# A change to a kernel

A Trainium2 kernel in Tile. Each change is traced through the code before it is run; then its result is given, and at the end why.

## The reference

~~~python
import numpy as np
import jax
import jax.numpy as jnp
def _softmax(x, axis=-1):
    return jax.nn.softmax(x, axis=axis)
def _gelu(x):
    return jax.nn.gelu(x, approximate=True)
def _silu(x):
    return jax.nn.silu(x)
def _sigmoid(x):
    return jax.nn.sigmoid(x)
def _layernorm(x, axis=-1, eps=1e-05):
    m = jnp.mean(x, axis=axis, keepdims=True)
    v = jnp.var(x, axis=axis, keepdims=True)
    return (x - m) / jnp.sqrt(v + eps)
def _scatter_add(tgt, idx, src, axis=0):
    return tgt.at[idx].add(src)
def _segment_sum(src, seg, n):
    return jax.ops.segment_sum(src, seg, n)
kernel_name = 'mk_cond_resid_d1_seqx_r2_26c2ff'
def setup_inputs(seed: int=0):
    np.random.seed(seed)
    _w = jnp.asarray
    def _rec_inputs():
        import jax
        import jax.numpy as jnp
        _rk = jax.random.key(seed)
        x = -0.000125 + 0.9999 * jax.random.normal(jax.random.fold_in(_rk, 1), (32, 512, 512), jnp.float32)
        _lenS = 512 - jax.random.randint(jax.random.fold_in(_rk, 7), (32,), 0, max(1, 512 // 4) + 1, jnp.int32)
        _lenS2 = 512 - jax.random.randint(jax.random.fold_in(_rk, 8), (32,), 0, max(1, 512 // 4) + 1, jnp.int32)
        cond_1024 = -0.00493535 + 1.00056 * jax.random.normal(jax.random.fold_in(_rk, 11), (32, 512), jnp.float32)
        return (x, cond_1024)
    x, cond_1024 = _rec_inputs()
    def _L0_cond_setup():
        import jax, jax.numpy as jnp
        import numpy as np
        import math
        N, T, D, H = (64, 256, 512, 512)
        def lstm_forward(x, h0, Wx, Wh, b):
            Hd = h0.shape[1]
            xW = jnp.einsum('ntd,dg->ntg', x, Wx) + b
            c0 = jnp.zeros_like(h0)
            def step(carry, xw_t):
                prev_h, prev_c = carry
                a = xw_t + prev_h @ Wh
                i = jax.nn.sigmoid(a[:, :Hd])
                f = jax.nn.sigmoid(a[:, Hd:2 * Hd])
                o = jax.nn.sigmoid(a[:, 2 * Hd:3 * Hd])
                g = jnp.tanh(a[:, 3 * Hd:])
                next_c = f * prev_c + i * g
                next_h = o * jnp.tanh(next_c)
                return ((next_h, next_c), next_h)
            (_, _), hs = jax.lax.scan(step, (h0, c0), jnp.swapaxes(xW, 0, 1))
            return jnp.swapaxes(hs, 0, 1)
        key = jax.random.key(seed)
        k1, k2, k3, k4 = jax.random.split(key, 4)
        x = jax.random.normal(k1, (N, T, D), dtype=jnp.float32)
        h0 = jax.random.normal(k2, (N, H), dtype=jnp.float32)
        Wx = jax.random.normal(k3, (D, 4 * H), dtype=jnp.float32) / math.sqrt(D)
        Wh = jax.random.normal(k4, (H, 4 * H), dtype=jnp.float32) / math.sqrt(H)
        b = jnp.zeros((4 * H,), dtype=jnp.float32)
        return {'x': x, 'h0': h0, 'Wx': Wx, 'Wh': Wh, 'b': b}
    _L0_cond_all = _L0_cond_setup()
    _L0_cond_in = {k: v for k, v in _L0_cond_all.items() if k in ('Wx', 'Wh', 'b')}
    del _L0_cond_all
    return {'x': x, 'cond_1024': cond_1024, 'L0_cond_Wx': _L0_cond_in['Wx'], 'L0_cond_Wh': _L0_cond_in['Wh'], 'L0_cond_b': _L0_cond_in['b']}
def reference(x, cond_1024, L0_cond_Wx, L0_cond_Wh, L0_cond_b):
    import jax
    import jax.numpy as jnp
    def _L0_cond_ref(x, h0, Wx, Wh, b):
        import jax, jax.numpy as jnp
        import numpy as np
        import math
        N, T, D, H = (64, 256, 512, 512)
        def lstm_forward(x, h0, Wx, Wh, b):
            Hd = h0.shape[1]
            xW = jnp.einsum('ntd,dg->ntg', x, Wx) + b
            c0 = jnp.zeros_like(h0)
            def step(carry, xw_t):
                prev_h, prev_c = carry
                a = xw_t + prev_h @ Wh
                i = jax.nn.sigmoid(a[:, :Hd])
                f = jax.nn.sigmoid(a[:, Hd:2 * Hd])
                o = jax.nn.sigmoid(a[:, 2 * Hd:3 * Hd])
                g = jnp.tanh(a[:, 3 * Hd:])
                next_c = f * prev_c + i * g
                next_h = o * jnp.tanh(next_c)
                return ((next_h, next_c), next_h)
            (_, _), hs = jax.lax.scan(step, (h0, c0), jnp.swapaxes(xW, 0, 1))
            return jnp.swapaxes(hs, 0, 1)
        return lstm_forward(x, h0, Wx, Wh, b)
    x = x + _L0_cond_ref(x, cond_1024, L0_cond_Wx, L0_cond_Wh, L0_cond_b)
    return x
_drawn_inputs = setup_inputs
def setup_inputs(seed=0):
    import zlib
    import numpy as np
    out = dict(_drawn_inputs(seed))
    spreads = {'L0_cond_b': (0.0, 0.1)}
    factors = {}
    for name, (base, spread) in spreads.items():
        noise = np.random.default_rng([zlib.crc32(name.encode()), seed]).standard_normal(out[name].shape)
        drawn = base * np.exp(spread * noise) if base else spread * noise
        out[name] = jnp.asarray(drawn.astype(out[name].dtype))
    for name, factor in factors.items():
        out[name] = (out[name] * factor).astype(out[name].dtype)
    return out
~~~

## The kernel

This version passes the check below.

~~~python
from contextlib import ExitStack
import concourse.bass as bass
import concourse.tile as tile
from concourse import mybir
from concourse._compat import with_exitstack
F32 = mybir.dt.float32
AF = mybir.ActivationFunctionType
PSUM = bass.MemoryType.PSUM
DRAM = bass.MemoryType.DRAM
P = 128
B = 32
T = 512
NJ = 4
G = 4
TC = 8
NCHUNK = T // TC
H = P // 2
W = G * P
HW = G * H
HEAD = 20
GS = 24
NG = 20
TAIL = T - HEAD - NG * GS
R = 20
TAU = (1, 0, 2)
NS = NG * R
KEPT = 5
PARKED = 14
SEEDED = (7, *range(11, T))
AHEAD = 28
STREAM0 = HEAD + GS - AHEAD
END = HEAD + GS * NG - AHEAD
SPLIT = END + 2
LATE = (454, 456, 458, 460, 462, 470, 471)
FIRST = 7
HEAD_PLAINS = ((14, 15), (6, 16), (5, 17), (18, 19), (8, 11), (12,), (13,), (10,), (9,))
HEAD_STREAM = (0, 0, 0, 0, 0, 0, 36, 36, 60, 60, 60, 60, 64, 60, 64, 60)
AHEAD_OF_CELL = {8: 4}
V_DIRECT = (0, 2, 6, 9, 18, 19)
V_FIRST = (1,)
V_NEXT = (3,)
V_STEPS = ((4, 5, 7), (8, 10), (11, 12, 13, 14), (15, 16, 17))
V_ROOMS = (0, 1, 2, 3, 4, 5, 2, 1, 3, 0, 4, 5, 3, 2)
U_SUMS = {6: {3: 1, 5: -1}, 7: {1: 1, 6: 1}, 8: {2: 1, 3: -1}, 9: {2: 1, 7: -1}, 10: {0: 1, 1: -1}, 11: {0: 1, 4: -1}}
U_OF = [
    {2: -1, 4: 1}, {5: 1}, {4: 1, 5: -1}, {2: 1}, {2: 1, 5: -1},
    {8: 1}, {6: 1}, {0: -1, 5: 1}, {0: 1}, {1: -1, 5: 1},
    {10: 1}, {2: 1}, {9: 1}, {7: 1}, {8: 1},
    {10: 1}, {0: -1, 7: 1}, {0: 1}, {11: 1}, {9: 1, 11: 1},
]
V_SUMS = {8: {0: 1, 4: 1}, 9: {3: 1, 7: 1}, 10: {5: 1, 8: -1}, 11: {6: 1, 8: -1}, 12: {6: 1, 9: 1}, 13: {5: 1, 9: -1}}
V_OF = [
    {1: 1}, {9: 1}, {3: 1}, {1: 1, 13: 1}, {13: 1},
    {5: 1, 7: -1}, {5: 1}, {12: 1}, {2: 1, 12: 1}, {6: 1},
    {6: 1, 7: 1}, {2: 1, 11: 1}, {11: 1}, {8: 1}, {4: -1, 6: 1},
    {4: -1, 5: 1}, {10: 1}, {1: 1, 10: 1}, {2: 1}, {0: 1},
]
W_SUMS = {
    20: {6: -1, 13: 1}, 21: {1: 1, 7: -1}, 22: {12: -1, 9: 1}, 23: {1: 1, 4: -1}, 24: {16: 1, 20: 1},
    25: {3: 1, 23: 1}, 26: {14: 1, 22: 1}, 27: {15: 1, 24: 1}, 28: {9: 1, 21: 1},
}
W_OF = [
    {27: 1}, {17: 1, 24: 1}, {8: 1, 28: -1}, {10: -1, 28: 1},
    {13: 1, 26: 1}, {6: 1, 25: 1}, {11: 1, 13: 1, 22: 1}, {6: 1, 5: 1, 23: 1},
    {19: -1, 26: 1, 27: 1}, {0: 1, 25: 1}, {18: -1, 8: 1, 21: -1}, {1: 1, 2: 1},
]
BIAS_OF = {1: "b3", 3: "b1-b3", 8: "b2+b3", 11: "b2-b0", 13: "b0", 17: "b1-b0"}
ROW = ((1, 0), (5, 0), (6, 1), (3, 1), (7, 2), (2, 2), (4, 3))
LEFT = {1: 0, 2: 1, 4: 2, 5: 3, 6: 4, 7: 5, 3: 6}
RIGHT = {1: 0, 5: 1, 3: 2, 6: 3, 2: 4, 7: 5, 4: 6}
FILL = 107.0
PROD = 4 * 108.0
PLAIN = 16 * 214.4
def cost_dve(cols):
    return 150 + 1.05 * cols
class Weighted:
    def __init__(self):
        self.exprs = {}
        for i, terms in W_SUMS.items():
            self.exprs[i] = dict(terms)
        for i, terms in enumerate(W_OF):
            self.exprs["out", i] = dict(terms)
        self.uses = {}
        for terms in self.exprs.values():
            for i in terms:
                self.uses[i] = self.uses.get(i, 0) + 1
@with_exitstack
def kernel_body(
    ctx: ExitStack,
    tc: tile.TileContext,
    x: bass.AP,
    xg: bass.AP,
    h0: bass.AP,
    wx: bass.AP,
    wh: bass.AP,
    bias: bass.AP,
    out: bass.AP,
):
    nc = tc.nc
    add, sub = nc.vector.tensor_add, nc.vector.tensor_sub
    const = ctx.enter_context(tc.tile_pool(name="const", bufs=1))
    work = ctx.enter_context(tc.tile_pool(name="work", bufs=1))
    dram = ctx.enter_context(tc.tile_pool(name="dram", bufs=1, space=DRAM))
    psum = ctx.enter_context(tc.tile_pool(name="psum", bufs=1, space=PSUM))
    xbank = [psum.tile([P, W], F32, name=f"xbank_{i}") for i in range(5)]
    bbank = psum.tile([P, W], F32, name="bbank")
    gbank = [psum.tile([P, W], F32, name=f"gbank_{i}") for i in range(2)]
    NC = 11
    r1 = const.tile([P, 8, 4, HW], F32, name="r1")
    cbuf = const.tile([P, NC, 4, HW], F32, name="cbuf")
    r2 = cbuf[:, 0:8]
    wh_sb = const.tile([P, NJ, NJ, W], F32, name="wh_sb")
    vring = const.tile([P, 3, 7, HW], F32, name="vring")
    ubuf = const.tile([P, 6, 7, P], F32, name="ubuf")
    xs0 = const.tile([P, 6, 8, P], F32, name="xs0")
    xs1 = r1[:, 0:6].rearrange("p a b c -> p (a b c)").rearrange("p (k s m) -> p k s m", k=6, s=8)
    xs = [xs0, xs1]
    xnat = const.tile([P, 3, TC, NJ, B], F32, name="xnat")
    seeds_own = const.tile([P, 2, W], F32, name="seeds_own")
    seeds = [r1[:, 6 + i // 2, i % 2 * 2 : i % 2 * 2 + 2].rearrange("p s c -> p (s c)") for i in range(4)]
    seeds += [seeds_own[:, i] for i in range(2)]
    bias_full = const.tile([P, W], F32, name="bias_full")
    xw = const.tile([P, 3, W], F32, name="xw")
    vdram = dram.tile([R + 3, P, 7, HW], F32, name="vdram")
    xwd = [dram.tile([6, P, NJ, W], F32, name=f"xwd_{i}") for i in range(2)]
    kept = dram.tile([HEAD - PARKED, P, W], F32, name="kept")
    spare = xnat[:, 2].rearrange("p t q b -> p (t q b)").rearrange("p (s c) -> p s c", s=4)
    def buf_of(i):
        return spare if i == NC else cbuf[:, i]
    def xslot(c):
        return 2 if c in (2, NCHUNK - 1) else c % 2
    def load_x(c, a=0, b=TC):
        nc.sync.dma_start(
            out=xnat[:, xslot(c), a:b].rearrange("p t q b -> p (t q b)"), in_=x[c][:, a * P : b * P]
        )
    def x_of(t):
        return xnat[:, xslot(t // TC), t % TC]
    x_early = seeds_own[:, 0].rearrange("p (t q b) -> p t q b", t=TC // 2, q=NJ)
    def x_plain(t):
        return x_early[:, t % 4] if T - 12 <= t < T - TC else x_of(t)
    late_weights = [False]
    late_r = xs0.rearrange("p k s m -> p k (s m)").rearrange("p k (s c) -> p k s c", s=4)
    def raw(blk):
        return (late_r if late_weights[0] and blk < 6 else r1)[:, blk]
    def plain_block(t, c, bank):
        ko, ki = divmod(c, 2)
        for j in range(NJ):
            w = raw(ko * 4 + j)
            dst = bank[j * B : (j + 1) * B]
            pieces = [(dst[:, 0:HW], w[:, 2 * ki + 1]), (dst[:, HW:W], w[:, 2 * ki])]
            for n, (d, m) in enumerate(pieces):
                nc.tensor.matmul(
                    d, x_of(t)[:, c], m, start=c == 0 and n == 0, stop=True, skip_group_check=True
                )
    def plain_part(t, c, q, n, bank):
        ko, ki = divmod(c, 2)
        a = q % 2 * P
        for j in range(NJ):
            nc.tensor.matmul(
                bank[j * B : (j + 1) * B, q * P : (q + n) * P],
                x_plain(t)[:, c],
                raw(ko * 4 + j)[:, 2 * ki + 1 - q // 2, a : a + n * P],
                start=c == 0 and q == 0,
                stop=True,
                skip_group_check=True,
            )
    def late_load(c, a, b):
        rows = wx[c].rearrange("p (j s c) -> p j s c", j=NJ, s=2)
        dst = late_r if a < 6 else r1
        return lambda: nc.sync.dma_start(
            out=dst[:, a:b, c % 2 * 2 : c % 2 * 2 + 2], in_=rows[:, a % 4 : a % 4 + b - a]
        )
    late_loads = [late_load(0, 0, 4), late_load(1, 0, 4), late_load(2, 4, 6), late_load(3, 4, 6)]
    late_loads += [lambda: nc.sync.dma_start(out=seeds_own[:, 0], in_=x[NCHUNK - 2][:, TC // 2 * P : TC * P])]
    late_loads += [late_load(2, 6, 8), late_load(3, 6, 8)]
    state = {}
    sring = [work.tile([P, 2, 4, H], F32, name=f"s_{i}") for i in range(2)]
    oring = [work.tile([P, 2, H], F32, name=f"o_{i}") for i in range(1)]
    prod = work.tile([P, 2, 2, H], F32, name="prod")
    tanh_c = work.tile([P, P], F32, name="tanh_c")
    hbuf = work.tile([P, P], F32, name="hbuf")
    htr = [work.tile([P, NJ, B], F32, name=f"ht_{i}") for i in range(2)]
    ocr = [work.tile([P, 2, NJ, B], F32, name=f"oc_{i}") for i in range(2)]
    x_last = vring[:, 0, 0, 0:P]
    h_init = htr[1]
    state["ht"] = h_init
    HALVES = [slice(0, H), slice(H, P)]
    PAIRS = [[xbank[0], xbank[1]], [gbank[0], gbank[1]]]
    def is_split(t):
        return t >= SPLIT
    def bank_of(t):
        if t < 9:
            g0, g1 = gbank
            return [g0, g1, xbank[3], xbank[4], xbank[0], g1, g0, g1, xbank[4]][t]
        return gbank[t % 2]
    def half_of(t, i):
        if is_split(t):
            return PAIRS[t % 2][i][:, 0:HW]
        return bank_of(t)[:, i * HW : (i + 1) * HW]
    def h_part(t):
        if is_split(t):
            order = [(i, k) for i, ks in ((0, (0, 1)), (1, (0,)), (0, (2, 3)), (1, (1, 2, 3))) for k in ks]
        else:
            order = [(None, k) for k in range(NJ)]
        for i, k in order:
            dst = bank_of(t) if i is None else half_of(t, i)
            for j in range(NJ):
                m = wh_sb[:, k, j] if i is None else wh_sb[:, k, j, i * HW : (i + 1) * HW]
                nc.tensor.matmul(
                    dst[j * B : (j + 1) * B], state["ht"][:, k], m, start=False, stop=True, skip_group_check=True
                )
    def cell(t):
        n, tt = divmod(t, TC)
        s, nxt = sring[t % 2], sring[(t + 1) % 2]
        o = oring[0]
        ht = htr[t % 2]
        by_gate = lambda a: a.rearrange("p (h g u) -> p h g u", g=G, u=H)
        for part in [(0,), (1,)] if is_split(t) else [(0, 1)]:
            i = slice(part[0], part[-1] + 1)
            units = slice(H * part[0], H * (part[-1] + 1))
            g = by_gate(half_of(t, part[0])) if is_split(t) else by_gate(bank_of(t))
            for n_, u in enumerate(part):
                nc.scalar.activation(s[:, u, 0:2], g[:, n_, 0:2], AF.Sigmoid)
                nc.scalar.activation(s[:, u, 2], g[:, n_, 3], AF.Tanh)
            nc.scalar.activation(o[:, i], g[:, :, 2], AF.Sigmoid)
            for u in part:
                nc.vector.tensor_mul(prod[:, u], s[:, u, 0:2], s[:, u, 2:4])
                add(nxt[:, u, 3], prod[:, u, 0], prod[:, u, 1])
            for u in part:
                nc.scalar.activation(tanh_c[:, HALVES[u]], nxt[:, u, 3], AF.Tanh)
            for u in part:
                nc.vector.tensor_mul(hbuf[:, HALVES[u]], o[:, u], tanh_c[:, HALVES[u]])
                if t < T - 1:
                    nc.vector.transpose(ht[:, 2 * u : 2 * u + 2].rearrange("p q b -> p (q b)"), hbuf[:, HALVES[u]])
            if t == T - 1:
                add(tanh_c[:, units], hbuf[:, units], x_last[:, units])
                nc.sync.dma_start(out=out[n][:, tt * P + units.start : tt * P + units.stop], in_=tanh_c[:, units])
        if t == T - 1:
            return
        state["ht"] = ht
        oc = ocr[t // 2 % 2]
        (nc.gpsimd if t < T - 8 else nc.vector).tensor_add(oc[:, tt % 2], x_of(t), ht)
        if tt % 2 == 1 or t == T - 2:
            m = tt % 2 + 1
            stores.append(
                lambda: nc.sync.dma_start(
                    out=out[n][:, (tt + 1 - m) * P : (tt + 1) * P],
                    in_=oc[:, 0:m].rearrange("p t q b -> p (t q b)"),
                )
            )
            if t == T - 2:
                stores.pop()()
    stores = []
    free_c = [*range(6), 8, 9, 10]
    last_x = []
    free_u = [2, 3, 4, 5, 0, 1]
    room = {"dve": 0.0}
    def take(pool):
        assert pool, "no buffer left"
        return pool.pop(0)
    def flat(a):
        return a.rearrange("p a b -> p (a b)")
    slots = {}
    class Group:
        def __init__(self, g):
            self.g = g
            self.w = Weighted()
            self.left = {i: dict(t) for i, t in self.w.exprs.items()}
            self.part = {}
            self.have = {}
            self.uses = dict(self.w.uses)
            self.users = {}
            for e, terms in self.w.exprs.items():
                for i in terms:
                    self.users.setdefault(i, []).append(e)
            self.u = {}
            self.u_uses = {}
            for terms in [*U_SUMS.values(), *U_OF]:
                for i in terms:
                    if i > 5:
                        self.u_uses[i] = self.u_uses.get(i, 0) + 1
            self.u_slot = {}
    groups = {}
    wqueue = []
    done_blocks = []
    def group(g):
        if g not in groups:
            groups[g] = Group(g)
        return groups[g]
    def c_of(i):
        return flat(buf_of(i))
    def ready(gr, src):
        for e in gr.users.get(src, ()):
            left = gr.left[e]
            avail = [i for i in left if i in gr.have]
            if e in gr.part or len(avail) >= 2:
                while avail:
                    if e not in gr.part:
                        a = next((i for i in avail if left[i] > 0), None)
                        if a is None or len(avail) < 2:
                            break
                        avail.remove(a)
                        b = avail.pop(0)
                        wqueue.append((gr, e, a, b, left.pop(b)))
                        left.pop(a)
                        gr.part[e] = True
                    else:
                        b = avail.pop(0)
                        wqueue.append((gr, e, None, b, left.pop(b)))
            if len(gr.w.exprs[e]) == 1:
                output(gr, e, gr.have[src], src)
    def output(gr, e, buf, src):
        done_blocks.append((gr, e[1], buf, src))
    def release(gr, i):
        gr.uses[i] -= 1
        if gr.uses[i] == 0:
            free_c.append(gr.have[i])
    def w_op():
        gr, e, a, b, sign = wqueue.pop(0)
        op = add if sign > 0 else sub
        bb = gr.have[b]
        if a is None:
            dst = src = gr.part[e]
        else:
            src = gr.have[a]
            if gr.uses[a] == 1:
                dst, gr.uses[a] = src, 0
            elif gr.uses[b] == 1:
                dst, gr.uses[b] = bb, 0
            else:
                dst = take(free_c)
            gr.part[e] = dst
            if gr.uses[a]:
                gr.uses[a] -= 1
        op(c_of(dst), c_of(src), c_of(bb))
        if gr.uses[b]:
            release(gr, b)
        room["dve"] -= cost_dve(1024)
        if not gr.left[e] and not any(q[0] is gr and q[1] == e for q in wqueue):
            if isinstance(e, tuple):
                output(gr, e, dst, None)
            else:
                gr.have[e] = dst
                ready(gr, e)
        store_blocks()
    def store_blocks():
        for gr, o, buf, src in done_blocks:
            mo, j = divmod(o, 4)
            tau = TAU.index(mo)
            nc.sync.dma_start(
                out=xwd[gr.g % 2][2 * tau : 2 * tau + 2, :, j].rearrange("m p c -> p m c"),
                in_=buf_of(buf).rearrange("p (m n) c -> p m (n c)", m=2),
            )
            if src is None:
                free_c.append(buf)
            else:
                release(gr, src)
            gr.stored = getattr(gr, "stored", 0) + 1
        done_blocks.clear()
    def u_block(gr, i):
        if i < 6:
            return flat(xs[gr.g % 2][:, i, 1:8])
        return flat(ubuf[:, gr.u[i]])
    def u_op(gr, terms):
        (a, sa), (b, sb) = sorted(terms.items(), key=lambda v: -v[1])
        dst = take(free_u)
        (add if sb > 0 else sub)(flat(ubuf[:, dst]), u_block(gr, a), u_block(gr, b))
        room["dve"] -= cost_dve(896)
        for i in (a, b):
            if i > 5:
                gr.u_uses[i] -= 1
                if gr.u_uses[i] == 0:
                    free_u.append(gr.u[i])
        return dst
    u_made = [0]
    def make_sum(gr, i):
        if i > 5 and i not in gr.u:
            for k in U_SUMS[i]:
                make_sum(gr, k)
            gr.u[i] = u_op(gr, U_SUMS[i])
    def make_u(slot):
        while u_made[0] <= min(slot, NS - 1):
            gr = group(u_made[0] // R)
            s = u_made[0] % R
            terms = U_OF[s]
            for i in terms:
                make_sum(gr, i)
            gr.u_slot[s] = u_op(gr, terms) if len(terms) > 1 else None
            u_made[0] += 1
    def left_of(gr, s, r):
        if gr.u_slot[s] is not None:
            return ubuf[:, gr.u_slot[s], LEFT[r]]
        (i,) = U_OF[s]
        if i < 6:
            return xs[gr.g % 2][:, i, 1 + LEFT[r]]
        return ubuf[:, gr.u[i], LEFT[r]]
    def left_done(gr, s):
        if gr.u_slot[s] is not None:
            free_u.append(gr.u_slot[s])
        else:
            (i,) = U_OF[s]
            if i > 5:
                gr.u_uses[i] -= 1
                if gr.u_uses[i] == 0:
                    free_u.append(gr.u[i])
    def load_group(g):
        nc.sync.dma_start(
            out=xs[g % 2][:, :, 0:4],
            in_=xg[g].rearrange("p (k s m) -> p k s m", k=6, s=4),
        )
    def pair_sum(g, i):
        z = xs[g % 2]
        a21, a11, a12, a22, s1, s2, s3, s4 = (z[:, :, n] for n in range(8))
        if i == 0:
            add(s1, a21, a22)
        elif i == 1:
            sub(s2, s1, a11)
        elif i == 2:
            sub(s3, a11, a21)
        else:
            sub(s4, a12, s2)
        room["dve"] -= cost_dve(768)
    items = []
    for row in range(NS + 3):
        for r, back in ROW:
            if 0 <= row - back < NS:
                items.append((row, row - back, r))
    pos = [0]
    finished = []
    wait_at_end = [False]
    def emit_matmuls(n):
        while n > 0 and pos[0] < 4 * len(items):
            i, q = divmod(pos[0], 4)
            row, slot, r = items[i]
            gr, s = group(slot // R), slot % R
            xb = xbank[slot % 5]
            if q == 0 and any(f in finished for f in needs(slot, r)):
                if wait_at_end[0]:
                    return
                evacuate()
            if r == 2:
                dst = bbank[:, slot % 2 * HW : (slot % 2 + 1) * HW]
            elif r in (5, 3):
                dst = xb[:, HW:W]
            else:
                dst = xb[:, 0:HW]
            start = q == 0 and (r == 2 or (r == 1 and s not in BIAS_OF))
            size = 4 if q == 0 and n >= 4 else 2
            cols = slice(q * HW // 4, (q + size) * HW // 4)
            for j in range(4):
                nc.tensor.matmul(
                    dst[j * B : (j + 1) * B, cols],
                    left_of(gr, s, r)[:, j * B : (j + 1) * B],
                    vring[:, row % 3, RIGHT[r], cols],
                    start=start,
                    stop=True,
                    skip_group_check=True,
                )
            pos[0] += size
            n -= size
            if pos[0] % 4 == 0:
                finished.append((slot, r))
                if r == 4:
                    left_done(gr, s)
    def needs(slot, r):
        if r == 1:
            return ((slot - 5, 4),)
        if r == 2:
            return ((slot - 2, 2),)
        return {5: (), 6: ((slot, 5),), 3: ((slot, 5),), 7: ((slot, 3),), 4: ((slot, 7),)}[r]
    seeded = [0]
    def seed_banks(n):
        last = (pos[0] + n - 1) // 4
        for i in range(seeded[0], min(last + 1, len(items))):
            row, slot, r = items[i]
            if r == 1 and slot % R in BIAS_OF:
                nc.scalar.copy(xbank[slot % 5], seed_tile[BIAS_OF[slot % R]])
        seeded[0] = max(seeded[0], last + 1)
    def u_ahead(n):
        last = min((pos[0] + n - 1) // 4, len(items) - 1)
        if last >= 0:
            make_u(max(items[i][1] for i in range(max(0, last - 7), last + 1)))
    def evacuate():
        for slot, r in finished:
            gr, s = group(slot // R), slot % R
            xb = xbank[slot % 5]
            if r == 5:
                gr.have[s, "c"] = take(free_c)
                t = buf_of(gr.have[s, "c"])
                nc.scalar.copy(t[:, 0:4:3], xb.rearrange("p (n c) -> p n c", n=2))
                continue
            if r in (1, 6):
                continue
            t = buf_of(gr.have[s, "c"])
            if r == 2:
                add(t[:, 0], bbank[:, slot % 2 * HW : (slot % 2 + 1) * HW], t[:, 0])
                room["dve"] -= cost_dve(256)
            elif r == 3:
                nc.scalar.copy(t[:, 1], xb[:, 0:HW])
                add(t[:, 1], xb[:, HW:W], t[:, 1])
                room["dve"] -= cost_dve(256)
            elif r == 7:
                add(t[:, 3], xb[:, 0:HW], t[:, 3])
                room["dve"] -= cost_dve(256)
            else:
                nc.scalar.copy(t[:, 2], xb[:, 0:HW])
                gr.have[s] = gr.have.pop((s, "c"))
                ready(gr, s)
        finished.clear()
    v_loaded = [0]
    def load_v(row):
        rr = row % R
        cut = min(2 * rr + 2, 7)
        parts = []
        if row < NS:
            parts.append((rr, 0, cut))
        if row >= R and cut < 7:
            parts.append((rr + R, cut, 7))
        for n, a, b in parts:
            nc.sync.dma_start(out=vring[:, row % 3, a:b], in_=vdram[n, :, a:b])
    def load_v_ahead():
        row = items[min(pos[0] // 4, len(items) - 1)][0]
        while v_loaded[0] <= min(row + 2, NS + 2):
            load_v(v_loaded[0])
            v_loaded[0] += 1
    def load_xw(t):
        dst = xw[:, t % 3]
        if t < HEAD:
            nc.sync.dma_start(out=dst, in_=kept[t - PARKED])
            return
        g, n = divmod(t - HEAD, GS)
        assert getattr(group(g), "stored", 0) >= 4 * (n // 8 + 1), (t, group(g).__dict__.get("stored"))
        m, q = divmod(n, 4)
        for j in range(NJ):
            nc.sync.dma_start(out=dst[j * B : (j + 1) * B], in_=xwd[g % 2][m, q * B : (q + 1) * B, j])
    xw_late = {}
    def seed_step(t):
        src = xw_late[t] if t in xw_late else xw[:, t % 3]
        if is_split(t):
            for i in range(2):
                nc.scalar.copy(half_of(t, i), src[:, i * HW : (i + 1) * HW])
        else:
            nc.scalar.copy(bank_of(t), src)
    vroom = [vring[:, i] for i in range(3)] + [
        ubuf[:, 2 * i : 2 * i + 2].rearrange("p a b c -> p (a b c)").rearrange("p (k c) -> p k c", k=7) for i in range(3)
    ]
    rooms = list(V_ROOMS)
    vt = {}
    def tail_sums(a, b):
        z, w = r1[:, a:b], r2[:, a:b]
        b12, b11, b22, b21 = (z[:, :, i] for i in range(4))
        t1, t2, t3, n4 = (w[:, :, i] for i in range(4))
        return [
            lambda: sub(t1, b12, b11),
            lambda: sub(t3, b22, b12),
            lambda: sub(t2, b22, t1),
            lambda: sub(n4, b21, t2),
        ]
    def v_parts(i):
        if i < 8:
            return r1[:, i, 1:4], r2[:, i, 0:3], r2[:, i, 3]
        return split_parts(vroom[vt[i]])
    def split_parts(v):
        return v[:, 0:5:2], v[:, 1:6:2], v[:, 6]
    def v_add(terms):
        (a, sa), (b, sb) = sorted(terms.items(), key=lambda v: -v[1])
        op = add if sb > 0 else sub
        dst = rooms.pop(0)
        if a > 7 and b > 7:
            op(flat(vroom[dst]), flat(vroom[vt[a]]), flat(vroom[vt[b]]))
        else:
            for d, pa, pb in zip(split_parts(vroom[dst]), v_parts(a), v_parts(b)):
                op(d, pa, pb)
        return dst
    def v_store(s, parts, whole=None):
        dma = lambda o, i: nc.sync.dma_start(out=o, in_=i)
        rows = vdram.rearrange("r p k c -> p r (k c)")
        def skewed(a, n):
            first = rows[:, s : s + 1, a * HW : (a + n) * HW]
            return bass.AP(
                tensor=first.tensor,
                offset=first.offset,
                ap=[first.ap[0], [P * 7 * HW + 2 * HW, 3], [1, n * HW]],
            )
        if whole is None:
            dma(skewed(0, 1), parts[0])
            dma(skewed(1, 1), parts[1])
        else:
            dma(skewed(0, 2), whole[:, 0:6].rearrange("p (d k) c -> p d (k c)", d=3))
        dma(vdram[s + 3, :, 6], parts[2])
    def v_sum(i):
        if i > 7 and i not in vt:
            for k in V_SUMS[i]:
                v_sum(k)
            vt[i] = v_add(V_SUMS[i])
    def v_slot(s):
        terms = V_OF[s]
        for i in terms:
            v_sum(i)
        if len(terms) > 1:
            d = v_add(terms)
            v_stores.append(lambda: v_store(s, split_parts(vroom[d]), vroom[d]))
        else:
            (i,) = terms
            parts = v_parts(i)
            v_stores.append(lambda: v_store(s, parts, vroom[vt[i]] if i > 7 else None))
    v_stores = []
    def flush_v():
        for f in v_stores:
            f()
        v_stores.clear()
    names = ("b0", "b1-b0", "b2-b0", "b2+b3", "b3", "b1-b3")
    seed_tile = {n: seeds[i] for i, n in enumerate(names)}
    def load_seeds(pairs, queue):
        for i, j in pairs:
            queue.dma_start(out=seeds[i], in_=bias[j : j + 1].to_broadcast([P, W]))
    def split_seeds(of):
        for i in of:
            sub(seeds[i][:, HW:W], seeds[i][:, HW:W], seeds[i][:, 0:HW])
    def early_seeds():
        split_seeds((4, 5))
        sub(seeds[5], seeds[5], seeds[4])
    raw_seeds = [cbuf[:, 6 + i // 2, i % 2 * 2 : i % 2 * 2 + 2].rearrange("p s c -> p (s c)") for i in range(4)]
    def load_raw_seeds():
        for i in range(3):
            nc.sync.dma_start(out=raw_seeds[i], in_=bias[i : i + 1].to_broadcast([P, W]))
    def late_seeds():
        q = raw_seeds
        for v in q[0:3]:
            sub(v[:, HW:W], v[:, HW:W], v[:, 0:HW])
        add(q[3], q[2], seeds[4])
        sub(q[2], q[2], q[0])
        sub(q[1], q[1], q[0])
    def move_seeds():
        whole = lambda t: t.rearrange("p a s c -> p (a s c)")
        nc.sync.dma_start(out=whole(r1[:, 6:8]), in_=whole(cbuf[:, 6:8]))
    parks = [cbuf[:, 8 + i // 2, i % 2 * 2 : i % 2 * 2 + 2].rearrange("p s c -> p (s c)") for i in range(6)]
    park_banks = [xbank[1], xbank[2], bbank]
    kept_stores = []
    parked = []
    def park_bank(p):
        if p not in parked:
            parked.append(p)
        return park_banks[parked.index(p) % 3]
    def keep(p):
        if p not in SEEDED:
            add(bank_of(p), bank_of(p), bias_full)
            return
        if p < PARKED:
            add(xw[:, p % 3], park_bank(p), bias_full)
            return
        n = p - PARKED
        dst = parks[n % 6]
        add(dst, park_bank(p), bias_full)
        kept_stores.append(lambda: nc.sync.dma_start(out=kept[n], in_=dst))
    with tc.manual_schedule():
        nc.vector.memset(sring[0], 0.0)
        nc.vector.memset(tanh_c, 0.0)
        nc.scalar.activation(hbuf, tanh_c, AF.Sigmoid)
        load_x(0, 0, 5)
        for c in range(4):
            ko, ki = divmod(c, 2)
            nc.sync.dma_start(
                out=r1[:, 4 * ko : 4 * ko + 4, 2 * ki : 2 * ki + 2].rearrange("p j s c -> p j (s c)"),
                in_=wx[c].rearrange("p (j c) -> p j c", j=NJ),
            )
        load_x(0, 5, 8)
        for j in range(NJ):
            nc.sync.dma_start(
                out=bias_full[j * B : (j + 1) * B], in_=bias[j : j + 1].to_broadcast([B, W])
            )
        nc.sync.dma_start(out=h_init.rearrange("p q b -> p (q b)"), in_=h0)
        for k in range(NJ):
            nc.sync.dma_start(
                out=wh_sb[:, k].rearrange("p j c -> p (j c)"), in_=wh[:, k * NJ * W : (k + 1) * NJ * W]
            )
        load_x(1)
        load_x(2, 0, 4)
        for n in range(6):
            for j in range(NJ):
                nc.tensor.matmul(
                    xbank[1 + n % 2][j * B : (j + 1) * B],
                    tanh_c[:, 0:B],
                    tanh_c.unsqueeze(1).to_broadcast([P, 4, P]),
                    start=True,
                    stop=True,
                )
        for c in range(4):
            for t in range(KEPT):
                plain_block(t, c, bank_of(t))
        for c in range(4):
            plain_block(FIRST, c, park_bank(FIRST))
        for f in tail_sums(0, 4) + tail_sums(4, 8):
            f()
        for s in V_DIRECT + V_FIRST:
            v_slot(s)
        flush_v()
        for t in range(KEPT):
            add(bank_of(t), bank_of(t), bias_full)
            if t == 1:
                for s in V_NEXT:
                    v_slot(s)
                flush_v()
        keep(FIRST)
        jobs = {}
        for t, ss in enumerate(V_STEPS):
            jobs.setdefault(t, []).extend([lambda s=s: v_slot(s) for s in ss])
        jobs[1].append(lambda: v_sum(8))
        jobs[4] = [early_seeds]
        jobs[5] = [lambda i=i: pair_sum(0, i) for i in range(4)] + [lambda: u_ahead(28)]
        jobs[8] = [late_seeds, move_seeds, lambda: free_c.extend((6, 7))]
        dve_jobs = []
        HEAD_STEPS = STREAM0
        n_plain = 0
        group_loaded = 1
        s_done = {0: 4}
        v_ready = False
        plain_tail = []
        tail_banks = [xbank[2], xbank[3]]
        for p in range(TAIL):
            plain_tail += [(p, c, q) for c in range(4) for q in range(4)]
        late_halves = []
        for t in range(T):
            h_part(t)
            for f in stores + (kept_stores if t > 5 else []):
                f()
            stores.clear()
            if t > 5:
                kept_stores.clear()
            store_blocks()
            c, rest = divmod(t + 6, TC)
            if rest == 0 and 3 <= c < NCHUNK - 1:
                load_x(c)
            if t == 3 * TC + 2:
                free_c.append(NC)
            if t >= SPLIT - 16 and not last_x and NC in free_c:
                free_c.remove(NC)
                last_x.append(t)
            if last_x and t == last_x[0] + 3:
                load_x(NCHUNK - 1)
            assert last_x or t < SPLIT - 4
            if t == 9:
                load_x(2, 4, 8)
            if t == 3:
                load_seeds(((4, 3), (5, 1)), nc.sync)
                load_group(0)
            if t == 6:
                load_raw_seeds()
            if PARKED <= t + 3 < HEAD + NG * GS:
                load_xw(t + 3)
            if t < HEAD_STEPS:
                plain = [("plain", p) for p in (HEAD_PLAINS[t] if t < len(HEAD_PLAINS) else ())]
                n_plain += len(plain)
                left = HEAD_STREAM[t]
                chunks = []
                if t > 6:
                    chunks.append(("stream", AHEAD_OF_CELL.get(t, 24)))
                    left -= chunks[0][1]
                while plain or left:
                    if plain:
                        chunks.append(plain.pop(0))
                    m = min(left, 12)
                    if m:
                        chunks.append(("stream", m))
                        left -= m
                assert t < HEAD_STEPS - 1 or sum(HEAD_STREAM) == R * 7 * 4
                todo = jobs.pop(t, [])
                plains = sum(k == "plain" for k, _ in chunks)
                for i, (kind, m) in enumerate(chunks):
                    if kind == "plain":
                        bank = park_bank(m) if m in SEEDED else bank_of(m)
                        room["dve"] = 3000.0
                        for cc in range(4):
                            plain_block(m, cc, bank)
                        if i == 0:
                            cell(t)
                            if t + 1 in SEEDED:
                                seed_step(t + 1)
                        keep(m)
                        plains -= 1
                        for _ in range(-(-len(todo) // (plains + 1))):
                            todo.pop(0)()
                            flush_v()
                    else:
                        load_v_ahead()
                        u_ahead(m)
                        if i == 0:
                            room["dve"] = min(room["dve"], 1000.0) + PLAIN
                        evacuate()
                        if t >= 10 and dve_jobs:
                            dve_jobs.pop(0)()
                        u_ahead(m + 24)
                        while wqueue and (room["dve"] > 800 or len(free_c) < 3):
                            w_op()
                        seed_banks(m)
                        emit_matmuls(m)
                        room["dve"] += m * PROD / 4
                        if i == 0:
                            cell(t)
                            room["dve"] -= 2500.0
                            if t + 1 in SEEDED:
                                seed_step(t + 1)
                if t >= 3:
                    load_v_ahead()
                if t == 8:
                    assert not v_stores
                    load_group(1)
                    group_loaded = 2
                    dve_jobs += [lambda i=i: pair_sum(1, i) for i in range(4)]
                continue
            target, after = (
                max(0, min(R * 7 * 4 + (t + i - STREAM0) * R * 7 * 2 // GS * 2, 4 * len(items)) - pos[0]) for i in (1, 2)
            )
            n = target
            wait_at_end[0] = t >= END - 2
            room["dve"] = 3800.0 + min(0.0, room["dve"])
            evacuate()
            seed_banks(n)
            if t + 1 < T:
                seed_step(t + 1)
            load_v_ahead()
            u_ahead(after)
            g_now = items[min(pos[0] // 4, len(items) - 1)][0] // R
            if group_loaded < NG and pos[0] >= 28 * (R * (group_loaded - 1) + 4):
                load_group(group_loaded)
                s_done[group_loaded] = 0
                group_loaded += 1
            g = group_loaded - 1
            if s_done.get(g, 4) < 4 and pos[0] >= 28 * (R * (g - 1) + 9) and room["dve"] > 900:
                pair_sum(g, s_done[g])
                s_done[g] += 1
            while wqueue and room["dve"] > 1000:
                w_op()
            if t == SPLIT - 9:
                late_weights[0] = True
            if t in LATE:
                late_loads.pop(0)()
            emit_matmuls(n)
            load_v_ahead()
            kept_late = []
            due = 0 if t < END else max(0, 10 - n) if t < SPLIT else 5
            while due and plain_tail:
                p, c, q = plain_tail[0]
                m = 2 if due > 1 and q % 2 == 0 else 1
                plain_part(HEAD + NG * GS + p, c, q, m, tail_banks[p % 2])
                del plain_tail[:m]
                due -= m
                if c == 3 and q + m == 4:
                    kept_late.append(p)
            cell(t)
            for p in kept_late:
                if not late_halves:
                    late = buf_of(take(free_c))
                    late_halves += [late[:, 0:2], late[:, 2:4]]
                dst = late_halves.pop(0).rearrange("p s c -> p (s c)")
                xw_late[HEAD + NG * GS + p] = dst
                add(dst, tail_banks[p % 2], bias_full)
            if t == T - 8:
                nc.vector.transpose(x_last, x_of(T - 1).rearrange("p q b -> p (q b)"))
_INS = ["x", "x_grouped", "cond_1024", "L0_cond_Wx", "L0_cond_Wh", "L0_cond_b"]
def _laid_out(name, a):
    import numpy as _np
    if name == "x":
        a = a.reshape(B, NCHUNK, TC, NJ, NJ, B).transpose(1, 3, 5, 2, 4, 0).reshape(NCHUNK, P, TC * P)
    elif name == "x_grouped":
        a = a[:, HEAD : HEAD + NG * GS]
        a = a.reshape(B, NG, 3, 2, 4, NJ, 2, 2, B)[:, :, [TAU.index(m) for m in range(3)]]
        a = a.transpose(1, 5, 8, 2, 6, 3, 7, 4, 0)
        a = a.reshape(NG, P, 3, 2, 4, 4, B)[:, :, :, :, [2, 0, 1, 3]]
        a = a.reshape(NG, P, 6 * 4 * P)
    elif name == "cond_1024":
        a = a.reshape(B, NJ, NJ, B).transpose(1, 3, 2, 0).reshape(P, P)
    elif name == "L0_cond_Wx":
        a = a.reshape(NJ, NJ, B, G, NJ, 2, H).transpose(1, 0, 2, 4, 5, 3, 6)[:, :, :, :, ::-1].reshape(4, P, NJ * W)
    elif name == "L0_cond_Wh":
        a = a.reshape(NJ, NJ, B, G, NJ, 2, H).transpose(0, 2, 1, 4, 5, 3, 6).reshape(P, NJ * NJ * W)
    else:
        a = a.reshape(G, NJ, 2, H).transpose(1, 2, 0, 3).reshape(NJ, W)
    return _np.ascontiguousarray(a)
def kernel(**inputs):
    import numpy as _np
    import concourse.bacc as _bacc
    import concourse.tile as _tile
    from concourse import mybir as _mybir
    from concourse.bass_utils import run_bass_kernel_spmd as _run
    nc = _bacc.Bacc("TRN2", target_bir_lowering=False, num_devices=1)
    arrays, args = {}, []
    for name in _INS:
        a = _laid_out(name, _np.asarray(inputs["x" if name == "x_grouped" else name]))
        arrays[f"in_{name}_dram"] = a
        args.append(nc.dram_tensor(f"in_{name}_dram", a.shape, _mybir.dt.from_np(a.dtype), kind="ExternalInput").ap())
    args.append(nc.dram_tensor("out_0_dram", (NCHUNK, P, TC * P), F32, kind="ExternalOutput").ap())
    with _tile.TileContext(nc) as tc:
        kernel_body(tc, *args)
    r = _run(nc, [arrays], core_ids=[0])
    got = r.results[0]["out_0_dram"]
    got = got.reshape(NCHUNK, NJ, B, TC, NJ, B).transpose(5, 0, 3, 1, 4, 2).reshape(B, T, NJ * P)
    got = _np.ascontiguousarray(got)
    last = r.results[0]["out_0_dram"][-1, :, (TC - 1) * P :]
    got[:, -1] = last.reshape(NJ, B, NJ * B).transpose(1, 0, 2).reshape(B, NJ * P)
    return got
~~~

## The check

Each version is built for the chip and then run in the instruction-level simulator with its race detector on. The run must end, and the outputs must be finite and agree with the reference within bounds. A version can fail by a data race, a semaphore race, a deadlock, NaN or inf, wrong values, a read of memory that it has not written, or a refusal by the build. The simulator fills memory that was never written with NaN and refuses most reads of bytes that still belong to an earlier tile. Tile gives a tile its slot at its first write; tiles of one tag take their slots in the order in which the code first writes them, while other ready work may be reordered; a deadlock over slots is found when the kernel is built.

## Change 1, to the kernel above

~~~diff
--- before.py
+++ after.py
@@ -125,8 +125,24 @@
     xwd = [dram.tile([6, P, NJ, W], F32, name=f"xwd_{i}") for i in range(2)]
     kept = dram.tile([HEAD - PARKED, P, W], F32, name="kept")
     spare = xnat[:, 2].rearrange("p t q b -> p (t q b)").rearrange("p (s c) -> p s c", s=4)
+    EXTRA = {NC + 1: 3, NC + 2: 5, NC + 3: 1}
+    extra_from = {NC + 1: (7, 0), NC + 2: (10, 5), NC + 3: (13, 0)}
+    lent = []
+    retired = []
     def buf_of(i):
+        if i in EXTRA:
+            return xs0[:, EXTRA[i]].rearrange("p s m -> p (s m)").rearrange("p (s c) -> p s c", s=4)
         return spare if i == NC else cbuf[:, i]
+    def lend():
+        for i, (made, row) in extra_from.items():
+            if i not in lent and u_made[0] >= made and pos[0] >= 28 * row:
+                lent.append(i)
+                free_c.append(i)
+    def retire():
+        for i in lent:
+            if i in free_c:
+                free_c.remove(i)
+                retired.append(i)
     def xslot(c):
         return 2 if c in (2, NCHUNK - 1) else c % 2
     def load_x(c, a=0, b=TC):
@@ -280,6 +296,7 @@
                     if i > 5:
                         self.u_uses[i] = self.u_uses.get(i, 0) + 1
             self.u_slot = {}
+            self.stored = [0, 0, 0]
     groups = {}
     wqueue = []
     done_blocks = []
@@ -316,7 +333,11 @@
         if gr.uses[i] == 0:
             free_c.append(gr.have[i])
     def w_op():
-        gr, e, a, b, sign = wqueue.pop(0)
+        first = wqueue[0]
+        if first[0].g == 0:
+            first = min(wqueue, key=lambda v: (v[0].g, TAU.index(v[1][1] // 4) if isinstance(v[1], tuple) else 0))
+        wqueue.remove(first)
+        gr, e, a, b, sign = first
         op = add if sign > 0 else sub
         bb = gr.have[b]
         if a is None:
@@ -355,7 +376,7 @@
                 free_c.append(buf)
             else:
                 release(gr, src)
-            gr.stored = getattr(gr, "stored", 0) + 1
+            gr.stored[tau] += 1
         done_blocks.clear()
     def u_block(gr, i):
         if i < 6:
@@ -403,10 +424,10 @@
                 gr.u_uses[i] -= 1
                 if gr.u_uses[i] == 0:
                     free_u.append(gr.u[i])
-    def load_group(g):
+    def load_group(g, a=0, b=6):
         nc.sync.dma_start(
-            out=xs[g % 2][:, :, 0:4],
-            in_=xg[g].rearrange("p (k s m) -> p k s m", k=6, s=4),
+            out=xs[g % 2][:, a:b, 0:4],
+            in_=xg[g].rearrange("p (k s m) -> p k s m", k=6, s=4)[:, a:b],
         )
     def pair_sum(g, i):
         z = xs[g % 2]
@@ -508,6 +529,13 @@
                 ready(gr, s)
         finished.clear()
     v_loaded = [0]
+    def raw_wx(s, d):
+        (i,) = V_OF[s]
+        ko, j = divmod(i, 4)
+        ki, h = divmod(1 + d, 2)
+        return wx[2 * ko + ki].rearrange("p (j s c) -> p j s c", j=NJ, s=2)[:, j, h]
+    def store_raw(s, d):
+        nc.sync.dma_start(out=vdram[s + d, :, 2 * d], in_=raw_wx(s, d))
     def load_v(row):
         rr = row % R
         cut = min(2 * rr + 2, 7)
@@ -517,7 +545,16 @@
         if row >= R and cut < 7:
             parts.append((rr + R, cut, 7))
         for n, a, b in parts:
-            nc.sync.dma_start(out=vring[:, row % 3, a:b], in_=vdram[n, :, a:b])
+            while a < b:
+                s, e = n - a // 2, b
+                if row < 2 * R and a in (0, 2, 4) and s in V_DIRECT:
+                    nc.sync.dma_start(out=vring[:, row % 3, a], in_=raw_wx(s, a // 2))
+                    a += 1
+                    continue
+                if row < 2 * R:
+                    e = next((k for k in (2, 4) if a < k < b and n - k // 2 in V_DIRECT), b)
+                nc.sync.dma_start(out=vring[:, row % 3, a:e], in_=vdram[n, :, a:e])
+                a = e
     def load_v_ahead():
         row = items[min(pos[0] // 4, len(items) - 1)][0]
         while v_loaded[0] <= min(row + 2, NS + 2):
@@ -529,7 +566,7 @@
             nc.sync.dma_start(out=dst, in_=kept[t - PARKED])
             return
         g, n = divmod(t - HEAD, GS)
-        assert getattr(group(g), "stored", 0) >= 4 * (n // 8 + 1), (t, group(g).__dict__.get("stored"))
+        assert group(g).stored[n // 8] == 4, (t, group(g).stored)
         m, q = divmod(n, 4)
         for j in range(NJ):
             nc.sync.dma_start(out=dst[j * B : (j + 1) * B], in_=xwd[g % 2][m, q * B : (q + 1) * B, j])
@@ -583,7 +620,6 @@
                 ap=[first.ap[0], [P * 7 * HW + 2 * HW, 3], [1, n * HW]],
             )
         if whole is None:
-            dma(skewed(0, 1), parts[0])
             dma(skewed(1, 1), parts[1])
         else:
             dma(skewed(0, 2), whole[:, 0:6].rearrange("p (d k) c -> p d (k c)", d=3))
@@ -632,8 +668,8 @@
         sub(q[2], q[2], q[0])
         sub(q[1], q[1], q[0])
     def move_seeds():
-        whole = lambda t: t.rearrange("p a s c -> p (a s c)")
-        nc.sync.dma_start(out=whole(r1[:, 6:8]), in_=whole(cbuf[:, 6:8]))
+        for i in (6, 7):
+            nc.scalar.copy(flat(r1[:, i]), flat(cbuf[:, i]))
     parks = [cbuf[:, 8 + i // 2, i % 2 * 2 : i % 2 * 2 + 2].rearrange("p s c -> p (s c)") for i in range(6)]
     park_banks = [xbank[1], xbank[2], bbank]
     kept_stores = []
@@ -722,10 +758,10 @@
         late_halves = []
         for t in range(T):
             h_part(t)
-            for f in stores + (kept_stores if t > 5 else []):
+            for f in stores + (kept_stores if t > 3 else []):
                 f()
             stores.clear()
-            if t > 5:
+            if t > 3:
                 kept_stores.clear()
             store_blocks()
             c, rest = divmod(t + 6, TC)
@@ -739,12 +775,17 @@
             if last_x and t == last_x[0] + 3:
                 load_x(NCHUNK - 1)
             assert last_x or t < SPLIT - 4
-            if t == 9:
+            if t == 12:
                 load_x(2, 4, 8)
+            if 9 <= t < 12:
+                load_group(1, 2 * t - 18, 2 * t - 16)
+            if HEAD - 2 <= t < HEAD - 2 + 3 * len(V_DIRECT):
+                s, d = divmod(t - HEAD + 2, 3)
+                store_raw(V_DIRECT[s], d)
             if t == 3:
                 load_seeds(((4, 3), (5, 1)), nc.sync)
                 load_group(0)
-            if t == 6:
+            if t == 5:
                 load_raw_seeds()
             if PARKED <= t + 3 < HEAD + NG * GS:
                 load_xw(t + 3)
@@ -787,7 +828,7 @@
                         if i == 0:
                             room["dve"] = min(room["dve"], 1000.0) + PLAIN
                         evacuate()
-                        if t >= 10 and dve_jobs:
+                        if i < 2 and dve_jobs:
                             dve_jobs.pop(0)()
                         u_ahead(m + 24)
                         while wqueue and (room["dve"] > 800 or len(free_c) < 3):
@@ -802,9 +843,9 @@
                                 seed_step(t + 1)
                 if t >= 3:
                     load_v_ahead()
-                if t == 8:
+                lend()
+                if t == 11:
                     assert not v_stores
-                    load_group(1)
                     group_loaded = 2
                     dve_jobs += [lambda i=i: pair_sum(1, i) for i in range(4)]
                 continue
@@ -812,6 +853,9 @@
                 max(0, min(R * 7 * 4 + (t + i - STREAM0) * R * 7 * 2 // GS * 2, 4 * len(items)) - pos[0]) for i in (1, 2)
             )
             n = target
+            retire()
+            if t == HEAD_STEPS:
+                room["dve"] = max(room["dve"], -1500.0)
             wait_at_end[0] = t >= END - 2
             room["dve"] = 3800.0 + min(0.0, room["dve"])
             evacuate()
@@ -821,7 +865,7 @@
             load_v_ahead()
             u_ahead(after)
             g_now = items[min(pos[0] // 4, len(items) - 1)][0] // R
-            if group_loaded < NG and pos[0] >= 28 * (R * (group_loaded - 1) + 4):
+            if group_loaded < NG and pos[0] >= 28 * (R * (group_loaded - 1) + 4) and len(retired) == len(lent):
                 load_group(group_loaded)
                 s_done[group_loaded] = 0
                 group_loaded += 1
~~~

### Trace

1. The diff, in order.
- `EXTRA`, `buf_of`, `lend`, `retire`: ids 12, 13, 14 become 1024-column views of `xs0[:, 3]`, `xs0[:, 5]`, `xs0[:, 1]`.
- `stored` becomes a list per tau; `w_op` picks by `min` for group 0; the assert in `load_xw` tests one tau.
- `load_group(g, a, b)` loads a range of blocks.
- `raw_wx`, `store_raw`, `load_v`: direct V pieces come from `wx` for rows below 40; `dma(skewed(0, 1), parts[0])` goes.
- `move_seeds`: two ACT copies replace one DMA.
- `kept_stores` flush from t=4; `load_raw_seeds` at t=5; `load_x(2, 4, 8)` at t=12; `load_group(1)` in thirds at t=9..11; `store_raw` at t=18..35.
- `dve_jobs` appended at t=11 and popped for `i < 2`; `lend()` in the head; `retire()` and a room floor in steady steps; `load_group` also waits for retirement.

2. Are the extra views well formed? `xs0` is [P, 6, 8, 128], so one block is 8*128 = 1024 = 4*256 contiguous columns, the shape of `cbuf[:, i]`. `NC` is 11, so keys 12..14 collide with neither `cbuf` 0..10 nor `spare` 11. No tile is added. Closed.

3. Is a lent block still needed by group 0?
- Block 3 feeds U_SUMS 6 and 8. Sum 8 is made for slot 5, sum 6 for slot 6, so `u_made >= 7` covers it.
- Block 5 feeds sum 6 and slots 1, 2, 4, 7, 9; `u_made >= 10` covers these. Slot 1 is `{5: 1}`, read directly by matmuls until row 4. Rows 0..4 hold 2+4+6+7+7 = 26 items, pos 104; the gate is 28*5 = 140. Covered.
- Block 1 feeds sums 7 (made for slot 12 through sum 9) and 10 (slot 10), and slot 9; `u_made >= 13` covers it.
The other direct slots use blocks 2 and 0, not lent. `pair_sum(0, i)` runs at t=5, before any loan. The write follows the reads in traced order, so the dependency tracking orders it.

4. `w_op` order. Could an op with `a is None` be chosen before the op that sets `part[e]` to a buffer? All ops of one `e` have the same key, and `min` returns the earliest of equals. The opening op was queued first. Keys are `("out", i)` or ints, and `TAU.index(i // 4)` takes 0..2. `uses` counts are held per term, so reordering expressions does not overwrite a live source.

5. Tau assert for group 0. At t=17, `load_xw(20)` needs `stored[0] == 4`: outputs 4..7 of mo=1. They need sums 22, 23, 25, 26 and slots up to 14. Slot 14's r=4 is at row 17, item 116, pos 468. HEAD_STREAM totals 72, 132, 192, 252, 312, 376, 436, 500, 560 at the ends of t=7..15, so it is finished in t=14. Steps 14 and 15 each add at least 60*108 = 6480 of room, and the new key prefers these ops. Tau 1 is due at t=25 and tau 2 at t=33, with the last group 0 slot done at pos 608 (t=18). Room per steady step is 3800 against about 3100 of work. The asserts look met.

6. V pieces. `v_parts(i)[0]` is `r1[:, i, 1:4]`, and `skewed(0, 1)` put part d into `vdram[s + d, :, 2d]`. `r1[:, 4ko + j, 2ki + h]` was loaded from `wx[2ko + ki]`, block j, half h. `raw_wx` uses `divmod(i, 4)` and `divmod(1 + d, 2)`: the same bytes. The slots with one term below 8 are 0, 2, 6, 9, 18, 19, exactly V_DIRECT, so no other slot loses its store.
`load_v`, row 0: n=0, a=0, b=2: s=0 is direct, so `vring[:, 0, 0]` comes from `wx`, then a=1..2 from `vdram[0]`. Row 1: b=4, a=0, s=1 is not direct; k=2 gives slot 0, so e=2; then a=2 raw, a=3 from DRAM. Row 20: parts (0,0,2) and (20,2,7): a=2 gives s=19 raw, 3..4 from DRAM, a=4 gives s=18 raw, then 5..7. Every column is covered once.

7. Is the removed piece in DRAM before row 40 reads it? `store_raw` spans t=18..35, 18 pieces for 6 slots times 3. Row 40 is loaded once pos is in row 38, which starts at 28*38-36 = 1028. After t=35 pos is 560 + (20*280//24)*2 = 1026, still row 37. So row 40 is issued at t=36, after the last store. Only two columns of margin, but it closes. The Trainium skill (DMA: Bandwidth & Descriptors) says two DMAs on one queue are not ordered and the reader must wait for the completion semaphore; here `vdram` is a Tile tile, so the write-to-read wait is generated.

8. Group 1 load. `xs1` lies over `r1[:, 0:6]`. The last head plain is t=8 (p=9), and the V slots end at t=3. Ranges (0,2), (2,4), (4,6) cover six blocks. Pair sums go two per step at t=12 and t=13, in order s1, s2, s3, s4. The first group 1 U is asked for when the look-ahead reaches item 131, pos 524, in t=14. Closed.

9. Seeds. `load_raw_seeds` at t=5 overwrites `cbuf` 6 and 7, read as `r2` by V adds until t=3. At t=8 the chunks are stream 4, plain 9, then streams; `todo` runs after plain 9, so `late_seeds` and the ACT copies into `r1[:, 6:8]` follow the last weight read. Both operands are SBUF fp32, legal on ScalarE. The first seed in `r1` is slot 8, pos near 28*8-36 = 188, in t=9. Buffers 6 and 7 are freed only after the copies are traced.

10. Parks. p=14..19 are kept by t=3; the flush at t=4 stores all six. `load_xw(14)` is at t=11. `load_x(2, 4, 8)` at t=12 serves t=20..23; the early plains reach only t=19.

11. Retirement. Could an extra stay with group 1 and delay `load_group(2)` past its use? Free extras go at the start of t=16, before `evacuate`. Within the head, group 1 takes only for (20, 5), which finishes after the second chunk of t=15. Its buffer serves W_OF[9] with sum 25, ready after slots 3 and 4, so it frees around t=26. Group 0 buffers free soon after t=18. Group 2's U terms are needed near t=36 or later, and pair sums begin at pos 812, t=26. There is slack of roughly ten steps. A group 1 take of an extra released in the same step needs a nearly empty front of `free_c`; it cannot be excluded without counting every buffer.

12. Could `take` find nothing at t=16? The head forces `w_op` while `len(free_c) < 3`, with 14 buffers instead of 11; the steady pool falls to the former 11, while the backlog is helped by the room floor. A free list made entirely of extras at t=16 would trip the assert, and the rotation from the front makes that unlikely.

13. Forecast. No race, stale read or shape fault is found. The riskiest new access is the read of `vdram` for row 40, closed by `store_raw` ending at t=35 against pos 1026. What remains is the buffer count in steps 11 and 12, which would show as a build assert or wrong values. A pass is expected.

Verdict before the run: it passes the check (chance of passing: 83 in 100).

### Result

The version passed the check.

## Why change 1 passed

A near version produced NaN or inf:

~~~text
NonfiniteError: xwd_0_85 has 16384 nan elements, 100%
~~~

From that version to this one:

~~~diff
--- before.py
+++ after.py
@@ -126,6 +126,6 @@
     kept = dram.tile([HEAD - PARKED, P, W], F32, name="kept")
     spare = xnat[:, 2].rearrange("p t q b -> p (t q b)").rearrange("p (s c) -> p s c", s=4)
-    EXTRA = {NC + 1: 3, NC + 2: 5, NC + 3: 1, NC + 4: 2}
-    extra_from = {NC + 1: (7, 0), NC + 2: (10, 5), NC + 3: (13, 0), NC + 4: (13, 15)}
+    EXTRA = {NC + 1: 3, NC + 2: 5, NC + 3: 1}
+    extra_from = {NC + 1: (7, 0), NC + 2: (10, 5), NC + 3: (13, 0)}
     lent = []
     retired = []
@@ -297,4 +297,5 @@
                         self.u_uses[i] = self.u_uses.get(i, 0) + 1
             self.u_slot = {}
+            self.stored = [0, 0, 0]
     groups = {}
     wqueue = []
@@ -333,5 +334,9 @@
             free_c.append(gr.have[i])
     def w_op():
-        gr, e, a, b, sign = wqueue.pop(0)
+        first = wqueue[0]
+        if first[0].g == 0:
+            first = min(wqueue, key=lambda v: (v[0].g, TAU.index(v[1][1] // 4) if isinstance(v[1], tuple) else 0))
+        wqueue.remove(first)
+        gr, e, a, b, sign = first
         op = add if sign > 0 else sub
         bb = gr.have[b]
@@ -372,5 +377,5 @@
             else:
                 release(gr, src)
-            gr.stored = getattr(gr, "stored", 0) + 1
+            gr.stored[tau] += 1
         done_blocks.clear()
     def u_block(gr, i):
@@ -562,5 +567,5 @@
             return
         g, n = divmod(t - HEAD, GS)
-        assert getattr(group(g), "stored", 0) >= 4 * (n // 8 + 1), (t, group(g).__dict__.get("stored"))
+        assert group(g).stored[n // 8] == 4, (t, group(g).stored)
         m, q = divmod(n, 4)
         for j in range(NJ):
@@ -827,5 +832,5 @@
                             dve_jobs.pop(0)()
                         u_ahead(m + 24)
-                        while print("Q",t, i, m, int(room["dve"]), len(free_c), len(wqueue)) or wqueue and (room["dve"] > 800 or len(free_c) < 3):
+                        while wqueue and (room["dve"] > 800 or len(free_c) < 3):
                             w_op()
                         seed_banks(m)
~~~

The tightest place is `load_xw(20)` at t=17. It reads outputs 4 to 7 of `xwd[0]`, and all four must be stored by then. The new `min(wqueue, ...)` serves that tau, tied with the intermediate sums, before the other two, and `group(g).stored[n // 8] == 4` makes a miss a build assert.

The near version had `wqueue.pop(0)` and one total, `stored >= 4 * (n // 8 + 1)`. Outputs 11, 9, 7, 5, 2 and 3 need no slot past 10, while outputs 4 and 6 both need slot 13. A total of four could therefore be reached with tau 0 incomplete. The message fits: 16384 = 32*512, one `xwd[g % 2][m, q * B : (q + 1) * B, j]` load with every element unwritten. The output was likely 4 or 6, that is j = 0 or 2; the message does not name it.

Lending block 2 was not itself unsafe. Its last direct reader, slot 11, ends at pos 384, before the gate of 420. The fourth spare buffer likely only let W work lag.

The kernel before the change had the same total and queue order. Its own pace of W work likely protected it: fewer free buffers trip `len(free_c) < 3` sooner. The deciding rule, that a count must name the blocks read, comes from the code; the NaN comes from the message.

On a chip. No chip run of this version is shown, and a pass in the simulator leaves that open.

The trace in hindsight. The forecast was right. Step 5 decided it: it named the four outputs and slot 14 at pos 468, but closed on estimated DVE room ("The asserts look met"), not a count of queued operations. It did not see that the old total could pass with the wrong outputs.

Step 8 is false in "pos 524, in t=14". The last look-ahead of t=14 is pos 496 with 28 more, 523 // 4 = item 130, so item 131 is first asked for in t=15. The sums at t=12 and t=13 still precede it.

Step 11 is off by one in "pair sums begin at pos 812, t=26". The test reads `pos[0]` before the step's matmuls, and at t=26 that is 560 + (10*280//24)*2 = 792. The step ends at 816, so the first group 2 pair sum comes at t=27 at the earliest, still well before group 2's U terms.

Steps 11 and 12 rested on a guess about free buffers. The pass settles that no `take` failed and every stored assert held. The row 40 count in step 7 recounts correctly, but its two is the distance to row 38 in units of `pos[0]`, each a quarter of a 256-column product, and not columns of margin: the store of t=35 is traced before that step's `load_v_ahead`.

To carry over. When work that fills a DRAM buffer is reordered or given more buffers, check that the guard before each read counts the very blocks read, not a total over all blocks, and that the queue order finishes those blocks first.
